# A change to a kernel

A Trainium2 kernel in Tile for eight cores. Each change is traced through the code before it is run; then its result is given, and at the end why.

## The inputs

From the reference program:

~~~python
kernel_name = 'mk_vit_tower_d1_tok_img768_r4_bc7ff5'
~~~

The reference program's inputs, by name, type and shape, before any split over the cores:

~~~text
x: bfloat16 [32, 3, 96, 96]
L0_tok_W: bfloat16 [192, 768]
L0_tok_b: bfloat16 [192]
L0_tok_ln_w: bfloat16 [192]
L0_tok_ln_b: bfloat16 [192]
L0_attn_ln_gamma: bfloat16 [192]
L0_attn_ln_beta: bfloat16 [192]
L0_attn_w_qkv: bfloat16 [2304, 192]
L0_attn_w_out: bfloat16 [192, 768]
L0_attn_b_out: bfloat16 [192]
L0_ffn_wr: bfloat16 [16, 192]
L0_ffn_w1: bfloat16 [16, 768, 192]
L0_ffn_b1: bfloat16 [16, 768]
L0_ffn_w2: bfloat16 [16, 192, 768]
L0_ffn_b2: bfloat16 [16, 192]
~~~

## The kernel

This version passes the check below.

~~~python
from contextlib import ExitStack
from concourse import bass, mybir
from concourse.masks import make_identity
F32 = mybir.dt.float32
BF = mybir.dt.bfloat16
HF = mybir.dt.float16
ALU = mybir.AluOpType
ACT = mybir.ActivationFunctionType
AX = mybir.AxisListType
GROUPS = [list(range(8))]
EIGHT = ("core_a", "core_b", "hbm")
EPS = 1e-5
def input_shard_spec():
    return {
        "x": (EIGHT, None, None, None),
        "L0_ffn_w1": (EIGHT, None, None),
        "L0_ffn_b1": (EIGHT, None),
        "L0_ffn_w2": (EIGHT, None, None),
    }
def kernel(tc, ins, outs):
    with ExitStack() as es:
        body(tc, ins, outs, es)
def body(tc, ins, outs, es):
    nc = tc.nc
    x, out = ins["x"], outs[0]
    V, S, G, T = nc.vector, nc.scalar, nc.gpsimd, nc.tensor
    pool = es.enter_context(tc.sbuf_pool(name="sb", bufs=1))
    psum = es.enter_context(tc.psum_pool(name="ps", bufs=7))
    psw = es.enter_context(tc.psum_pool(name="psw", bufs=1))
    es.enter_context(tc.manual_schedule())
    def sb(shape, dt, name):
        return pool.tile(shape, dt, name=name)
    def ps(name):
        return psum.tile([128, 512], F32, name=name, tag="ps")
    def psh(name, dt=HF):
        return psum.tile([128, 1024], dt, name=name, tag="ps")
    warm_in = sb([128, 256], HF, "warm_in")
    warm_out = psw.tile([128, 512], F32, name="warm_out")
    V.memset(warm_in[:], 0.0)
    def warm(k, n=256):
        for _ in range(k):
            T.matmul(warm_out[:, 0:n], warm_in[:, 0:128], warm_in[:, 0:n], start=True, stop=True)
    S.preload_act_table_set("natural_log_exp_and_others")
    xt = sb([72, 1536], BF, "xt")
    xflat = x[:, :, :, :].rearrange("n c (b r) w -> (n c b) (r w)", b=6)
    nc.sync.dma_start(out=xt[:], in_=xflat)
    wT = sb([128, 6, 192], BF, "wT")
    nc.sync.dma_start_transpose(out=wT[:], in_=ins["L0_tok_W"][:, :])
    ident = sb([128, 128], HF, "ident")
    make_identity(nc, ident[:])
    rows = sb([1, 192 + 224], BF, "rows")
    lnw = sb([72, 192], BF, "lnw")
    lnb = sb([72, 192], BF, "lnb")
    gb = sb([2, 192], BF, "gb")
    b1r = sb([12, 128], BF, "b1r")
    G.dma_start(out=rows[:, 0:192], in_=ins["L0_tok_b"][:].unsqueeze(0))
    G.dma_start(out=rows[:, 192:384], in_=ins["L0_attn_b_out"][:].unsqueeze(0))
    G.dma_start(out=lnw[:], in_=ins["L0_tok_ln_w"][:].partition_broadcast(72))
    G.dma_start(out=lnb[:], in_=ins["L0_tok_ln_b"][:].partition_broadcast(72))
    G.dma_start(out=gb[0:1, :], in_=ins["L0_attn_ln_gamma"][:].unsqueeze(0))
    G.dma_start(out=gb[1:2, :], in_=ins["L0_attn_ln_beta"][:].unsqueeze(0))
    G.dma_start(out=b1r[:], in_=ins["L0_ffn_b1"][:, :].flatten().rearrange("(p f) -> p f", p=12))
    wr = sb([16, 192], BF, "wr")
    woN = sb([128, 768], BF, "woN")
    woN2 = sb([64, 768], BF, "woN2")
    nc.sync.dma_start(out=wr[:], in_=ins["L0_ffn_wr"][:, :])
    nc.sync.dma_start(out=woN[:], in_=ins["L0_attn_w_out"][0:128, :])
    nc.sync.dma_start(out=woN2[:], in_=ins["L0_attn_w_out"][128:192, :])
    wqA = sb([128, 1, 2304], BF, "wqA")
    wqB = sb([128, 1, 2304], BF, "wqB")
    nc.sync.dma_start_transpose(out=wqA[:], in_=ins["L0_attn_w_qkv"][:, 0:128])
    nc.sync.dma_start_transpose(out=wqB[:], in_=ins["L0_attn_w_qkv"][:, 64:192])
    b2r = sb([16, 192], BF, "b2r")
    woT = sb([128, 6, 192], BF, "woT")
    nc.sync.dma_start_transpose(out=woT[:], in_=ins["L0_attn_w_out"][:, :])
    nc.sync.dma_start(out=b2r[:], in_=ins["L0_ffn_b2"][:, :])
    w1A = sb([128, 1, 1536], BF, "w1A")
    w1B = sb([128, 1, 1536], BF, "w1B")
    w1f = ins["L0_ffn_w1"][:, :, :].rearrange("e f d -> (e f) d")
    nc.sync.dma_start_transpose(out=w1A[:], in_=w1f[:, 0:128])
    nc.sync.dma_start_transpose(out=w1B[:], in_=w1f[:, 64:192])
    w2T = sb([128, 6, 384], BF, "w2T")
    nc.sync.dma_start_transpose(out=w2T[:], in_=ins["L0_ffn_w2"][:, :, :].rearrange("e d f -> (e d) f"))
    ones = sb([128, 128], HF, "ones")
    V.memset(ones[:], 1.0)
    epst = sb([72, 2], F32, "epst")
    V.memset(epst[:, 0:1], EPS)
    neg1 = sb([72, 1], F32, "neg1")
    V.memset(neg1[:], -1.0)
    V.memset(epst[:, 1:2], EPS * EPS)
    V.memset(rows[:, 384:416], 0.0)
    Vbd = sb([128, 4, 6, 2, 64], HF, "Vbd")
    P = [sb([128, 6, 2, 64], HF, f"P{a}") for a in range(2)]
    Q = sb([128, 6, 176], HF, "Q")
    K = sb([128, 6, 144], HF, "K")
    zT = sb([128, 2, 144], HF, "zT")
    V.memset(zT[0:64, 1, :], 0.0)
    V.memset(Q[:, :, 144:176], 0.0)
    V.memset(Vbd[:], 0.0)
    onesbd = sb([128, 2, 64], HF, "onesbd")
    V.memset(onesbd[:], 0.0)
    V.memset(onesbd[0:64, 0, :], 1.0)
    V.memset(onesbd[64:128, 1, :], 1.0)
    identf = sb([72, 72], F32, "identf")
    G.tensor_copy(identf[:], ident[:72, :72])
    for a in range(2):
        G.memset(P[a][:], 0.0)
    tri = sb([72, 72], HF, "tri")
    G.affine_select(out=tri[:], in_=ones[:72, :72], compare_op=ALU.is_gt, fill=0.0, base=0,
                    pattern=[[1, 72]], channel_multiplier=-1)
    iot = sb([72, 48], HF, "iot")
    G.iota(iot[:], pattern=[[1, 48]], base=-256, channel_multiplier=0, allow_small_or_imprecise_dtypes=True)
    send = [sb([128, 8, 2, 48], HF, f"send{l}") for l in range(2)]
    recv = [sb([128, 8, 2, 48], HF, f"recv{l}") for l in range(2)]
    for l in range(2):
        G.memset(send[l][0:64, :, 1, :], 0.0)
    xr = sb([72, 2, 6, 8, 16], BF, "xr")
    xT = sb([128, 2, 432], BF, "xT")
    identb = sb([72, 72], BF, "identb")
    V.tensor_copy(identb[:], ident[:72, :72])
    xv = xt[:].rearrange("p (h r w q) -> p h w r q", h=2, r=8, w=6, q=16)
    pts = []
    warm(10)
    for h in range(2):
        V.tensor_copy(xr[:, h], xv[:, h])
        pt = psh(f"xp{h}", BF)
        for w in range(6):
            c0 = ((w % 2) * 3 + w // 2) * 72
            T.transpose(pt[:, c0:c0 + 72], xr[:, h, w].rearrange("p r q -> p (r q)"), identb[:])
        pts.append(pt)
    for h in range(2):
        src = pts[h][:, 0:432].rearrange("p (k c b) -> p k c b", c=3, b=6)
        dst = xT[:, h, :].rearrange("p (k b c) -> p k c b", c=3, b=6)
        (V.tensor_copy if h == 0 else S.copy)(dst, src)
    wrs = sb([16, 2], F32, "wrs")
    wrc = sb([16, 192], F32, "wrc")
    V.reduce_sum(wrs[:, 0:1], wr[:], AX.X)
    V.tensor_scalar(wrs[:, 1:2], wrs[:, 0:1], 1.0 / 192, None, ALU.mult)
    V.tensor_scalar(wrc[:], wr[:], wrs[:, 1:2], None, ALU.subtract)
    warm(1)
    yp = [ps("yp0"), ps("yp1")]
    for g in range(2):
        T.matmul(yp[g][:72, 0:192], ones[0:1, :72], rows[:, 0:192], start=True, stop=False)
    for h in range(2):
        for g in range(2):
            for c in range(3):
                T.matmul(yp[g][:72, 0:192], xT[:, h, g * 216 + c:(g + 1) * 216:3], wT[:, c * 2 + h, :],
                         start=False, stop=(h == 1 and c == 2))
    pv = psh("pv", BF)
    T.transpose(pv[:, 0:2], gb[:, 0:128], identb[:2, :2])
    T.transpose(pv[:, 2:4], gb[:, 64:192], identb[:2, :2])
    T.transpose(pv[:, 4:16], b1r[:], identb[:12, :12])
    T.transpose(pv[:, 16:17], rows[:, 192:320], identb[:1, :1])
    T.transpose(pv[0:64, 18:19], rows[:, 320:384], identb[:1, :1])
    vec = sb([128, 20], F32, "vec")
    S.copy(vec[:, 0:17], pv[:, 0:17])
    S.copy(vec[0:64, 18:19], pv[0:64, 18:19])
    wp = ps("wp")
    T.transpose(wp[:, 0:16], wrc[:, 0:128], identf[:16, :16])
    T.transpose(wp[0:64, 16:32], wrc[:, 128:192], identf[:16, :16])
    wrT = sb([128, 2, 16], F32, "wrT")
    S.copy(wrT[:, 0, :], wp[:, 0:16])
    S.copy(wrT[0:64, 1, :], wp[0:64, 16:32])
    wrH = sb([128, 2, 2, 16], BF, "wrH")
    G.tensor_copy(wrH[:, 0, 0, :], wrT[:, 0, :])
    G.tensor_copy(wrH[0:64, 1, 0, :], wrT[0:64, 1, :])
    G.tensor_tensor(wrH[:, 0, 1, :], wrT[:, 0, :], wrH[:, 0, 0, :], ALU.subtract)
    G.tensor_tensor(wrH[0:64, 1, 1, :], wrT[0:64, 1, :], wrH[0:64, 1, 0, :], ALU.subtract)
    def stats(src, tag):
        st = sb([72, 6], F32, tag + "st")
        mv = sb([72, 2], F32, tag + "mv")
        V.bn_stats(st[:], src)
        V.bn_aggr(mv[:], st[:])
        return mv
    def rstd(mv, s1, k, tag):
        r = sb([72, 2], F32, tag + "rs")
        S.activation(r[:, 0:1], mv[:, 1:2], ACT.Ln, bias=epst[:, k:k + 1], scale=s1)
        S.activation(r[:, 1:2], r[:, 0:1], ACT.Exp, scale=-0.5)
        return r[:, 1:2]
    h0 = sb([72, 2, 192], F32, "h0")
    hw = sb([72, 2, 192], F32, "hw")
    z = sb([72, 2, 192], HF, "z")
    mv0 = [stats(yp[g][:72, 0:192], f"l0{g}") for g in range(2)]
    r0 = [rstd(mv0[g], 1.0, 0, f"l0{g}") for g in range(2)]
    for g in range(2):
        V.scalar_tensor_tensor(hw[:, g, :], yp[g][:72, 0:192], mv0[g][:, 0:1], lnw[:], ALU.subtract, ALU.mult)
    mv1, r1 = [], []
    for g in range(2):
        V.scalar_tensor_tensor(h0[:, g, :], hw[:, g, :], r0[g], lnb[:], ALU.mult, ALU.add)
        mv1.append(stats(h0[:, g, :], f"l1{g}"))
        r1.append(rstd(mv1[g], 1.0 + EPS, 1, f"l1{g}"))
    for g in range(2):
        V.tensor_scalar(z[:, g, :], h0[:, g, :], mv1[g][:, 0:1], r1[g], ALU.subtract, ALU.mult)
    hp = ps("hp")
    warm(4)
    pw = ps("pw")
    for t in range(6):
        o = pw[:, t * 32:(t + 1) * 32]
        T.matmul(o, woN[:, t * 128:(t + 1) * 128], wrH[:, 0].rearrange("p k e -> p (k e)"), start=True, stop=False)
        T.matmul(o, woN2[:, t * 128:(t + 1) * 128], wrH[0:64, 1].rearrange("p k e -> p (k e)"), start=False, stop=True)
    for g in range(2):
        T.transpose(hp[:, g * 72:(g + 1) * 72], h0[:, g, 0:128], identf[:])
        T.transpose(hp[0:64, 144 + g * 72:144 + (g + 1) * 72], h0[:, g, 128:192], identf[:])
        warm(3)
    wps = sb([128, 6, 2, 16], F32, "wps")
    S.copy(wps[:], pw[:, 0:192].rearrange("p (t k e) -> p t k e", t=6, k=2))
    woX = sb([128, 6, 224], BF, "woX")
    wpf = sb([128, 6, 16], F32, "wpf")
    G.tensor_tensor(wpf[:], wps[:, :, 0, :], wps[:, :, 1, :], ALU.add)
    G.tensor_copy(woX[:, :, 192:208], wpf[:])
    G.tensor_tensor(woX[:, :, 208:224], wpf[:], woX[:, :, 192:208], ALU.subtract)
    G.tensor_copy(woX[:, :, 0:192], woT[:])
    h0T = sb([128, 2, 144], F32, "h0T")
    zp = [psh("zp0"), psh("zp1")]
    for g in range(2):
        for s in range(2):
            T.transpose(zp[s][:, g * 72:(g + 1) * 72], z[:, g, s * 64:s * 64 + 128], ident[:72, :72])
        warm(3 if g == 0 else 2)
    for s in range(2):
        lo = 64 * s
        src = zp[s][lo:128, 0:144].rearrange("p (k n b) -> p k n b", n=4, b=6)
        dst = zT[lo:128, s, :].rearrange("p (n k b) -> p k n b", n=4, b=6)
        sc, bi = vec[lo:128, 2 * s:2 * s + 1], vec[lo:128, 2 * s + 1:2 * s + 2]
        if s == 0:
            V.tensor_scalar(dst, src, sc, bi, ALU.mult, ALU.add)
        else:
            S.activation(dst, src, ACT.Identity, scale=sc, bias=bi)
    wqs = [wqA[:, 0, :], wqB[:, 0, :]]
    for t0 in range(0, 6, 3):
        for which, dst in ((0, Q), (1, K)):
            pq = ps("pq")
            for t in range(3):
                c0 = which * 768 + (t0 + t) * 128
                for s in range(2):
                    T.matmul(pq[:, t * 144:(t + 1) * 144], wqs[s][:, c0:c0 + 128], zT[:, s, :], start=(s == 0), stop=(s == 1))
            src = pq[:, 0:432].rearrange("p (t c) -> p t c", t=3)
            if which == 0:
                S.copy(dst[:, t0:t0 + 3, 0:144], src)
            else:
                V.tensor_copy(dst[:, t0:t0 + 3, :], src)
    pvv = [None] * 4
    def vmm(n):
        pvv[n] = ps("pvv")
        for s in range(2):
            for hh in range(2):
                T.matmul(pvv[n][hh * 64:hh * 64 + 36, 0:384], zT[:, s, n * 36:n * 36 + 36],
                         wqs[s][:, 1536:2304].rearrange("c (t h d) -> c h t d", t=6, h=2)[:, hh],
                         start=(s == 0), stop=(s == 1))
    def vcopy(E, n, hh):
        r = slice(hh * 64, hh * 64 + 36)
        E(Vbd[r, n, :, hh, :], pvv[n][r, 0:384].rearrange("p (t d) -> p t d", t=6))
    vmm(0)
    Sp = [[ps(f"S{A}{hh}") for hh in range(2)] for A in range(2)]
    for A in range(2):
        for t in range(6):
            for a in range(2):
                for hh in range(2):
                    n = 2 * A + a
                    T.matmul(Sp[A][hh][a * 64:a * 64 + 64, t * 36:t * 36 + 36],
                             Q[hh * 64:hh * 64 + 64, t, n * 36:n * 36 + 64],
                             K[hh * 64:hh * 64 + 64, t, n * 36:n * 36 + 36], start=True, stop=True)
    vmm(1)
    vcopy(S.copy, 0, 0)
    vcopy(S.copy, 0, 1)
    S.activation(h0T[:, 0, :], hp[:, 0:144], ACT.Identity, bias=vec[:, 16:17])
    S.activation(h0T[0:64, 1, :], hp[0:64, 144:288], ACT.Identity, bias=vec[0:64, 18:19])
    mx = [sb([128, 2, 6], F32, f"mx{A}") for A in range(2)]
    E = [sb([128, 2, 6, 36], F32, f"E{A}") for A in range(2)]
    for A in range(2):
        sv = [Sp[A][hh][:, 0:216].rearrange("p (t s) -> p t s", t=6) for hh in range(2)]
        for hh in range(2):
            V.reduce_max(mx[A][:, hh, :], sv[hh], AX.X)
        for hh in range(2):
            V.tensor_tensor(E[A][:, hh], sv[hh], mx[A][:, hh, :].unsqueeze(2).to_broadcast([128, 6, 36]), ALU.subtract)
    vmm(2)
    vmm(3)
    vcopy(S.copy, 1, 0)
    OT = sb([128, 6, 2, 3, 4, 6], HF, "OT")
    PT = [sb([128, 6, 2, 36], HF, f"PTs{A}") for A in range(2)]
    rd = [sb([128, 432], F32, f"rd{A}") for A in range(2)]
    pt, po, pd = [None] * 2, [None] * 2, [None] * 2
    def expo(A):
        S.activation(P[A][:, :, :, 0:36].rearrange("p t h s -> p h t s"), E[A][:], ACT.Exp, scale=0.125)
    def ptr(A):
        pt[A] = psh(f"PT{A}")
        for t in range(6):
            T.transpose(pt[A][:, t * 128:(t + 1) * 128], P[A][:, t].rearrange("p h s -> p (h s)"), ident[:])
        S.copy(PT[A][:], pt[A][:, 0:768].rearrange("p (t a s) -> p t a s", t=6, a=2)[:, :, :, 0:36])
    def sums(A):
        pd[A] = ps(f"D{A}")
        T.matmul(pd[A][:, 0:432], onesbd[:].rearrange("p h d -> p (h d)"), PT[A][:].rearrange("p t a s -> p (t a s)"), start=True, stop=True)
    def recip(A):
        S.activation(rd[A][:], pd[A][:, 0:432], ACT.Ln)
        S.activation(rd[A][:], rd[A][:], ACT.Exp, scale=-1.0)
    def av(A):
        po[A] = ps(f"O{A}")
        for t in range(6):
            for a in range(2):
                T.matmul(po[A][:, t * 72 + a * 36: t * 72 + a * 36 + 36],
                         Vbd[:, 2 * A + a, t].rearrange("p h d -> p (h d)"), PT[A][:, t, a, :], start=True, stop=True)
    def ot(A):
        for a in range(2):
            o = po[A][:, 0:432].rearrange("p (t a k b) -> p t a k b", t=6, a=2, k=6)[:, :, a]
            d = rd[A][:].rearrange("p (t a k b) -> p t a k b", t=6, a=2, k=6)[:, :, a]
            V.tensor_tensor(OT[:, :, :, :, 2 * A + a, :].rearrange("p t g w b -> p t (g w) b"), o, d, ALU.mult)
    pj = [None] * 2
    expo(0)
    vcopy(S.copy, 1, 1)
    warm(2)
    ptr(0)
    expo(1)
    warm(2)
    sums(0)
    recip(0)
    ptr(1)
    for n in (2, 3):
        for hh in range(2):
            vcopy(V.tensor_copy, n, hh)
    av(0)
    ot(0)
    sums(1)
    recip(1)
    av(1)
    ot(1)
    pj = [ps("pj0"), ps("pj1")]
    for g in range(2):
        o = pj[g][:72, 0:224]
        T.matmul(o, ones[0:1, :72], rows[:, 192:416], start=True, stop=False)
        T.matmul(pj[g][:72, 192:208], h0T[:, 0, g * 72:(g + 1) * 72], wrT[:, 0, :], start=False, stop=False)
        T.matmul(pj[g][:72, 192:208], h0T[0:64, 1, g * 72:(g + 1) * 72], wrT[0:64, 1, :], start=False, stop=False)
    warm(4)
    for g in range(2):
        o = pj[g][:72, 0:224]
        for t in range(6):
            T.matmul(o, OT[:, t, g].rearrange("p w n b -> p (w n b)"), woX[:, t, :], start=False, stop=(t == 5))
    lg = sb([72, 2, 16], F32, "lg")
    lgm = sb([72, 2, 16], F32, "lgm")
    m8 = sb([72, 2, 8], F32, "m8")
    M = sb([72, 2, 16], HF, "M")
    h1 = sb([72, 2, 192], F32, "h1")
    xb = sb([72, 2, 192], HF, "xb")
    nmu = sb([72, 2], F32, "nmu")
    nb = sb([72, 2], F32, "nb")
    ex = sb([72, 2, 16], F32, "ex")
    ssum = sb([72, 2], F32, "ssum")
    pp = ps("pp")
    pos = sb([72, 2, 16], HF, "pos")
    def lg_(g):
        V.reduce_sum(lg[:, g, :], pj[g][:72, 192:224].rearrange("p (k e) -> p e k", k=2), AX.X)
    def h1_(g):
        V.tensor_tensor(h1[:, g, :], h0[:, g, :], pj[g][:72, 0:192], ALU.add)
    def mask_(g):
        V.tensor_scalar(M[:, g, :], lg[:, g, :], m8[:, g, 1:2], None, ALU.is_ge)
    st2 = [sb([72, 6], F32, f"st2{g}") for g in range(2)]
    mv2 = [sb([72, 2], F32, f"mv2{g}") for g in range(2)]
    r2 = [None] * 2
    def norm_(g):
        G.tensor_tensor(nmu[:, g:g + 1], mv2[g][:, 0:1], neg1[:], ALU.mult)
        G.tensor_tensor(lgm[:, g, :], lg[:, g, :], m8[:, g, 0:1].to_broadcast([72, 16]), ALU.subtract)
        r2[g] = rstd(mv2[g], 1.0, 0, f"l2{g}")
        S.activation(nb[:, g:g + 1], nmu[:, g:g + 1], ACT.Identity, scale=r2[g])
        S.activation(xb[:, g, :], h1[:, g, :], ACT.Identity, scale=r2[g], bias=nb[:, g:g + 1])
    lg_(0)
    h1_(0)
    V.max(m8[:, 0, :], lg[:, 0, :])
    V.bn_stats(st2[0][:], h1[:, 0, :])
    mask_(0)
    V.bn_aggr(mv2[0][:], st2[0][:])
    norm_(0)
    T.matmul(pp[:72, 0:16], tri[:], M[:, 0, :], start=True, stop=True)
    T.matmul(pp[:72, 16:32], ones[:72, :72], M[:, 0, :], start=True, stop=False)
    warm(3)
    h1_(1)
    lg_(1)
    V.bn_stats(st2[1][:], h1[:, 1, :])
    V.max(m8[:, 1, :], lg[:, 1, :])
    V.bn_aggr(mv2[1][:], st2[1][:])
    mask_(1)
    norm_(1)
    for g in range(2):
        S.activation(ex[:, g, :], lgm[:, g, :], ACT.Exp, scale=r2[g], accum_out=ssum[:, g:g + 1])
    T.matmul(pp[:72, 16:32], tri[:], M[:, 1, :], start=False, stop=True)
    warm(6)
    V.scalar_tensor_tensor(pos[:], M[:], -256.0, pp[:72, 0:32].rearrange("p (g e) -> p g e", g=2), ALU.mult, ALU.add)
    OH = sb([72, 2, 2, 3, 8, 16], HF, "OH")
    def onehot(E, g, l):
        a = pos[:, g, :].rearrange("p (j l) -> p l j", l=2)[:, l].unsqueeze(1).unsqueeze(3).to_broadcast([72, 3, 8, 16])
        b = iot[:].rearrange("p (t q) -> p t q", t=3).unsqueeze(2).to_broadcast([72, 3, 8, 16])
        E.tensor_tensor(OH[:, g, l], a, b, ALU.is_equal)
    for l in range(2):
        for g in range(2):
            onehot(V, g, l)
    base = sb([72, 2, 192], F32, "base")
    pd_ = []
    for l in range(2):
        for s in range(2):
            pg = ps("pg")
            pd_.append(pg)
            for g in range(2):
                T.matmul(pg[:, 0:384], xb[:, g, s * 64:s * 64 + 128], OH[:, g, l].rearrange("p t j q -> p j t q"),
                         start=(g == 0), stop=(g == 1))
            lo = 64 * s
            src = pg[lo:128, 0:384].rearrange("p (j c) -> p j c", j=8)
            if (l, s) == (0, 0):
                S.copy(send[l][lo:128, :, s, :], src)
                S.preload_act_table(ACT.Gelu)
            else:
                V.tensor_copy(send[l][lo:128, :, s, :], src)
    with tc.collective(replica_groups=GROUPS, shared_outs=[recv[0][:], recv[1][:]], sems=2) as cc:
        ns = []
        for l in range(2):
            ns.append(cc.remote_dma_broadcast_einops(
                recv[l][:].rearrange("p r s c -> p r (s c)"), send[l][:].rearrange("p r s c -> p r (s c)"),
                remote_sem=cc.sems[l], rearrange="R P S F -> S P R F"))
        for l in range(2):
            cc.wait_inc(cc.sems[l], ns[l], acquire=[recv[l][:]])
    warm(8)
    gate = sb([72, 2, 16], HF, "gate")
    V.reciprocal(ssum[:], ssum[:])
    for g in range(2):
        V.scalar_tensor_tensor(gate[:, g, :], ex[:, g, :], ssum[:, g:g + 1], M[:, g, :], ALU.mult, ALU.mult)
    OG = sb([72, 2, 2, 3, 8, 16], HF, "OG")
    for g in range(2):
        for l in range(2):
            a = gate[:, g, :].rearrange("p (j l) -> p l j", l=2)[:, l].unsqueeze(1).unsqueeze(3).to_broadcast([72, 3, 8, 16])
            V.tensor_tensor(OG[:, g, l], OH[:, g, l], a, ALU.mult)
    G.tensor_tensor(base[:], h1[:], xb[:], ALU.add)
    pgt = [psh("pgt0"), psh("pgt1")]
    GT = sb([128, 2, 6, 72], HF, "GT")
    gT = sb([16, 144], HF, "gT")
    def gate_transposes():
        for g in range(2):
            for q in range(6):
                l, t = divmod(q, 3)
                T.transpose(pgt[g][:, q * 72:(q + 1) * 72], OG[:, g, l, t].rearrange("p j q -> p (j q)"), ident[:72, :72])
            T.transpose(pgt[g][:16, 432:504], gate[:, g, :], ident[:72, :72])
            E = S.copy if g == 0 else V.tensor_copy
            E(GT[:, g].rearrange("p q c -> p (q c)"), pgt[g][:, 0:432])
            E(gT[:, g * 72:(g + 1) * 72], pgt[g][:16, 432:504])
    back = [sb([128, 3, 192], BF, f"back{l}") for l in range(2)]
    ysend = [sb([128, 3, 192], BF, f"ysend{l}") for l in range(2)]
    hid = sb([128, 2, 6, 3, 8, 16], BF, "hid")
    w1s = [w1A, w1B]
    def ffn1(l, m):
        ph = ps("ph")
        f0 = l * 768 + m * 128
        for s in range(2):
            T.matmul(ph[:, 0:384], w1s[s][:, 0, f0:f0 + 128], recv[l][:, :, s, :], start=(s == 0), stop=(s == 1))
        S.activation(hid[:, l, m].rearrange("p t r q -> p r t q"), ph[:, 0:384].rearrange("p (r t q) -> p r t q", r=8, t=3),
                     ACT.Gelu, bias=vec[:, 4 + l * 6 + m:5 + l * 6 + m])
    def ffn2(l, t):
        py = ps("py")
        for m in range(6):
            T.matmul(py[:, 0:192], hid[:, l, m, t].rearrange("p r q -> p (r q)"), w2T[:, m, l * 192:(l + 1) * 192],
                     start=(m == 0), stop=(m == 5))
        V.tensor_copy(ysend[l][:, t, :], py[:, 0:192])
    for m in range(6):
        ffn1(0, m)
    for m in range(6):
        ffn1(1, m)
        if m % 2 == 1:
            ffn2(0, m // 2)
    for t in range(3):
        ffn2(1, t)
    gate_transposes()
    with tc.collective(replica_groups=GROUPS, shared_outs=[back[0][:], back[1][:]], sems=2) as cc:
        ns = []
        for l in range(2):
            ns.append(cc.remote_dma_broadcast_einops(
                back[l][:].rearrange("p t d -> p (t d)"), ysend[l][:].rearrange("p t d -> p (t d)"),
                remote_sem=cc.sems[l], rearrange="R (S p) f -> S (R p) f", sizes=dict(p=16)))
        for l in range(2):
            cc.wait_inc(cc.sems[l], ns[l], acquire=[back[l][:]])
    pc = [ps("pc0"), ps("pc1")]
    for g in range(2):
        T.matmul(pc[g][:72, 0:192], gT[:, g * 72:(g + 1) * 72], b2r[:], start=True, stop=False)
    for l in range(2):
        for g in range(2):
            for t in range(3):
                T.matmul(pc[g][:72, 0:192], GT[:, g, l * 3 + t, :], back[l][:, t, :], start=False, stop=(l == 1 and t == 2))
    fin = sb([72, 2, 192], BF, "fin")
    for g in range(2):
        V.tensor_tensor(fin[:, g, :], base[:, g, :], pc[g][:72, 0:192], ALU.add)
    every = sb([72, 8, 384], BF, "every")
    with tc.collective(replica_groups=GROUPS, shared_outs=[every[:]], sems=1) as cc:
        n = cc.remote_dma_broadcast_einops(every[:], fin[:].rearrange("p g d -> p (g d)"), remote_sem=cc.sems[0], repeat="R p f -> S p R f")
        cc.wait_inc(cc.sems[0], n, acquire=[every[:]])
    o = out[:, :, :].rearrange("(r n) (b w g) d -> w (n b) r (g d)", r=8, b=6, w=3)
    for w in range(3):
        nc.sync.dma_start(out=o[w], in_=every[w * 24:(w + 1) * 24])
~~~

## The check

Each version is built for the chip and then run in the instruction-level simulator with its race detector on. The run must end, and the outputs must be finite and agree with the reference within bounds. A version can fail by a data race, a semaphore race, a deadlock, NaN or inf, wrong values, a read of memory that it has not written, or a refusal by the build. The simulator fills memory that was never written with NaN and refuses most reads of bytes that still belong to an earlier tile. Tile gives a tile its slot at its first write; tiles of one tag take their slots in the order in which the code first writes them, while other ready work may be reordered; a deadlock over slots is found when the kernel is built. The race detector takes semaphore waits and drains, with what follows from them, as order. Queue order serves between TensorE's matmuls and transposes, except in the row-tile case below; on another engine it does not order a compute instruction's write after an earlier compute instruction's read, whatever the distance. It also counts as data races, when nothing orders them, two engines on one PSUM bank and 32-partition quadrant, reads included; two matmuls from different row tiles of one tiling mode into one bank and quadrant; and two Pool instructions in which different Q7 cores both read or both write the same 16 partitions, the cores being counted from each operand's start partition. A wait on an engine's compute instruction covers its earlier compute instructions. Most reads of SBUF or PSUM bytes last written under another tensor's name are refused, padding included.

## Change 1, to the kernel above

~~~diff
--- before.py
+++ after.py
@@ -13,9 +13,6 @@
 def input_shard_spec():
     return {
         "x": (EIGHT, None, None, None),
-        "L0_ffn_w1": (EIGHT, None, None),
-        "L0_ffn_b1": (EIGHT, None),
-        "L0_ffn_w2": (EIGHT, None, None),
     }
 def kernel(tc, ins, outs):
     with ExitStack() as es:
@@ -59,7 +56,9 @@
     G.dma_start(out=lnb[:], in_=ins["L0_tok_ln_b"][:].partition_broadcast(72))
     G.dma_start(out=gb[0:1, :], in_=ins["L0_attn_ln_gamma"][:].unsqueeze(0))
     G.dma_start(out=gb[1:2, :], in_=ins["L0_attn_ln_beta"][:].unsqueeze(0))
-    G.dma_start(out=b1r[:], in_=ins["L0_ffn_b1"][:, :].flatten().rearrange("(p f) -> p f", p=12))
+    gpid = G.partition_id()
+    b1f = ins["L0_ffn_b1"][:, :].flatten().rearrange("(p f) -> p f", f=128)
+    G.dma_start(out=b1r[:], in_=b1f[bass.ds(gpid * 12, 12), :])
     wr = sb([16, 192], BF, "wr")
     woN = sb([128, 768], BF, "woN")
     woN2 = sb([64, 768], BF, "woN2")
@@ -77,10 +76,12 @@
     w1A = sb([128, 1, 1536], BF, "w1A")
     w1B = sb([128, 1, 1536], BF, "w1B")
     w1f = ins["L0_ffn_w1"][:, :, :].rearrange("e f d -> (e f) d")
-    nc.sync.dma_start_transpose(out=w1A[:], in_=w1f[:, 0:128])
-    nc.sync.dma_start_transpose(out=w1B[:], in_=w1f[:, 64:192])
+    w2f = ins["L0_ffn_w2"][:, :, :].rearrange("e d f -> (e d) f")
+    pid = nc.sync.partition_id()
+    nc.sync.dma_start_transpose(out=w1A[:], in_=w1f[bass.ds(pid * 1536, 1536), 0:128])
+    nc.sync.dma_start_transpose(out=w1B[:], in_=w1f[bass.ds(pid * 1536, 1536), 64:192])
     w2T = sb([128, 6, 384], BF, "w2T")
-    nc.sync.dma_start_transpose(out=w2T[:], in_=ins["L0_ffn_w2"][:, :, :].rearrange("e d f -> (e d) f"))
+    nc.sync.dma_start_transpose(out=w2T[:], in_=w2f[bass.ds(pid * 384, 384), :])
     ones = sb([128, 128], HF, "ones")
     V.memset(ones[:], 1.0)
     epst = sb([72, 2], F32, "epst")
@@ -381,6 +382,8 @@
         S.activation(ex[:, g, :], lgm[:, g, :], ACT.Exp, scale=r2[g], accum_out=ssum[:, g:g + 1])
     T.matmul(pp[:72, 16:32], tri[:], M[:, 1, :], start=False, stop=True)
     warm(6)
+    T.matmul(pp[:1, 32:48], ones[:72, 0:1], M[:, 0, :], start=True, stop=False)
+    T.matmul(pp[:1, 32:48], ones[:72, 0:1], M[:, 1, :], start=False, stop=True)
     V.scalar_tensor_tensor(pos[:], M[:], -256.0, pp[:72, 0:32].rearrange("p (g e) -> p g e", g=2), ALU.mult, ALU.add)
     OH = sb([72, 2, 2, 3, 8, 16], HF, "OH")
     def onehot(E, g, l):
@@ -419,6 +422,13 @@
     V.reciprocal(ssum[:], ssum[:])
     for g in range(2):
         V.scalar_tensor_tensor(gate[:, g, :], ex[:, g, :], ssum[:, g:g + 1], M[:, g, :], ALU.mult, ALU.mult)
+    cnt = sb([1, 2], F32, "cnt")
+    cnti = sb([1, 1], mybir.dt.int32, "cnti")
+    gov = sb([72, 2, 16], F32, "gov")
+    V.reduce_max(cnt[:, 0:1], pp[:1, 32:48], AX.X)
+    V.tensor_copy(cnti[:], cnt[:, 0:1])
+    V.tensor_scalar(gov[:], pos[:], float(48 - 256), None, ALU.is_ge)
+    V.tensor_tensor(gov[:], gov[:], gate[:], ALU.mult)
     OG = sb([72, 2, 2, 3, 8, 16], HF, "OG")
     for g in range(2):
         for l in range(2):
@@ -478,6 +488,9 @@
         for g in range(2):
             for t in range(3):
                 T.matmul(pc[g][:72, 0:192], GT[:, g, l * 3 + t, :], back[l][:, t, :], start=False, stop=(l == 1 and t == 2))
+    over = nc.values_load(cnti[0:1, 0:1], min_val=0, max_val=144)
+    with tc.If(over > 48):
+        overflow(tc, ins, locals())
     fin = sb([72, 2, 192], BF, "fin")
     for g in range(2):
         V.tensor_tensor(fin[:, g, :], base[:, g, :], pc[g][:72, 0:192], ALU.add)
@@ -488,3 +501,57 @@
     o = out[:, :, :].rearrange("(r n) (b w g) d -> w (n b) r (g d)", r=8, b=6, w=3)
     for w in range(3):
         nc.sync.dma_start(out=o[w], in_=every[w * 24:(w + 1) * 24])
+def overflow(tc, ins, L):
+    nc = tc.nc
+    V, S, T = nc.vector, nc.scalar, nc.tensor
+    sb, ps, psh, ident, xb, gov, base = (L[k] for k in ("sb", "ps", "psh", "ident", "xb", "gov", "base"))
+    xo = sb([128, 2, 144], HF, "xo")
+    px = [psh("px0"), psh("px1")]
+    for g in range(2):
+        T.transpose(px[0][:, g * 72:(g + 1) * 72], xb[:, g, 0:128], ident[:72, :72])
+        T.transpose(px[1][0:64, g * 72:(g + 1) * 72], xb[:, g, 128:192], ident[:72, :72])
+    V.tensor_copy(xo[:, 0, :], px[0][:, 0:144])
+    V.tensor_copy(xo[0:64, 1, :], px[1][0:64, 0:144])
+    n1 = sb([128, 6, 192], BF, "n1")
+    n1h = sb([128, 6, 192], HF, "n1h")
+    n2 = sb([96, 2, 768], BF, "n2")
+    n2h = sb([96, 2, 768], HF, "n2h")
+    nb1 = sb([6, 128], BF, "nb1")
+    nb1h = sb([6, 128], HF, "nb1h")
+    b1c = sb([128, 6], F32, "b1c")
+    f1 = sb([128, 2, 768], BF, "f1")
+    f2 = sb([128, 6, 192], BF, "f2")
+    ho = sb([128, 6, 144], BF, "ho")
+    yo = sb([72, 2, 192], F32, "yo")
+    for e in range(16):
+        nc.sync.dma_start(out=n1[:], in_=ins["L0_ffn_w1"][e, :, :].rearrange("(m p) d -> p m d", p=128))
+        nc.sync.dma_start(out=n2[:], in_=ins["L0_ffn_w2"][e, :, :].rearrange("(s p) f -> p s f", p=96))
+        nc.sync.dma_start(out=nb1[:], in_=ins["L0_ffn_b1"][e, :].rearrange("(m p) -> m p", p=128))
+        V.tensor_copy(n1h[:], n1[:])
+        V.tensor_copy(n2h[:], n2[:])
+        V.tensor_copy(nb1h[:], nb1[:])
+        p0, p1 = psh("p0"), psh("p1")
+        for m in range(6):
+            T.transpose(p0[:, m * 128:(m + 1) * 128], n1h[:, m, 0:128], ident[:])
+            T.transpose(p1[0:64, m * 128:(m + 1) * 128], n1h[:, m, 128:192], ident[:])
+        V.tensor_copy(f1[:, 0, :], p0[:, 0:768])
+        V.tensor_copy(f1[0:64, 1, :], p1[0:64, 0:768])
+        pb = psh("pb")
+        T.transpose(pb[:, 0:6], nb1h[:], ident[:6, :6])
+        V.tensor_copy(b1c[:], pb[:, 0:6])
+        for h in range(2):
+            p2 = psh("p2")
+            for m in range(6):
+                T.transpose(p2[:, m * 96:(m + 1) * 96], n2h[:, h, m * 128:(m + 1) * 128], ident[:96, :96])
+            V.tensor_copy(f2[:, :, h * 96:(h + 1) * 96], p2[:, 0:576].rearrange("p (m d) -> p m d", m=6))
+        for m in range(6):
+            ph = ps("pho")
+            T.matmul(ph[:, 0:144], f1[:, 0, m * 128:(m + 1) * 128], xo[:, 0, :], start=True, stop=False)
+            T.matmul(ph[:, 0:144], f1[0:64, 1, m * 128:(m + 1) * 128], xo[0:64, 1, :], start=False, stop=True)
+            S.activation(ho[:, m, :], ph[:, 0:144], ACT.Gelu, bias=b1c[:, m:m + 1])
+        for g in range(2):
+            py = ps("pyo")
+            for m in range(6):
+                T.matmul(py[:72, 0:192], ho[:, m, g * 72:(g + 1) * 72], f2[:, m, :], start=(m == 0), stop=(m == 5))
+            V.tensor_scalar(yo[:, g, :], py[:72, 0:192], gov[:, g, e:e + 1], None, ALU.mult)
+            V.tensor_tensor(base[:, g, :], base[:, g, :], yo[:, g, :], ALU.add)
~~~

### Trace

**Step 1. Hunks in order.**
- `input_shard_spec` loses the three FFN entries, so each core sees full `L0_ffn_w1`, `L0_ffn_b1`, `L0_ffn_w2`.
- `b1r` is loaded from 12 rows at `gpid * 12`.
- `w1A`, `w1B`, `w2T` are transposed from rows at `pid * 1536` and `pid * 384`.
- Two matmuls write `pp[:1, 32:48]`, in a bank of tag `ps`.
- `cnt`, `cnti`, `gov` are new SBUF tiles, and `pp` is now read after the first collective.
- `nc.values_load` and `tc.If(over > 48)` come between the `pc` matmuls and `fin`.
- `overflow` adds eleven SBUF tiles, PSUM tiles of tag `ps`, 48 DMAs, and updates of `base`.

**Step 2. Do the sliced weights equal the former shards?** `for e in range(16)` indexes 16 experts, and `w1A` holds 1536 = 2 × 768 rows per core. `w1f` is then [12288, 192]. Core 0 takes rows 0 to 1535, core 3 takes 4608 to 6143, core 7 takes 10752 to 12287, and 7 × 1536 + 1536 = 12288 stays inside. `w2f` is [3072, 768]; core 7 takes 2688 to 3071. `b1f` has 12288 / 128 = 96 rows; core 7 takes 84 to 95. Row counts and destination shapes equal the old ones, so `[128, 1, 1536]` and `[128, 6, 384]` still fit. Column slices 0:128 and 64:192 are unchanged.

**Step 3. Legality of the dynamic source.** Each register belongs to the engine that issues: `gpid` from `G` for a Pool DMA, `pid` from `nc.sync` for the transposes. The transposes stay on one HWDGE queue with 2-byte data and SBUF destinations, as the Trainium skill's DMA page requires, and no second transposing stream appears. The Trainium skill does not say whether a register-held DRAM offset is allowed on a transpose; nothing printed forbids it. This remains a residual risk rather than a finding.

**Step 4. Does the new `start=True` damage `pp`?** Before it, `pp[:72, 0:16]` is a closed group, and `pp[:72, 16:32]` was opened with `ones` × `M[:, 0]` and closed by `tri` × `M[:, 1]` with `stop=True`. The new group follows that close in TensorE order. The Trainium skill's PSUM page states that `first_mm` clears bits over bank × quadrant but not data, so columns 0:32 keep their sums and no later matmul accumulates there. The second new matmul sees the bits for columns 32:48 set by the first and adds. Both contract over 72 partitions starting at 0, so they share one row tile with each other and with the earlier ones.

**Step 5. Could the `pos` read collide with those matmuls on the bank?** They are traced before `V.scalar_tensor_tensor(pos[:], ...)`. Tile serializes two engines on the same bank of one tensor, so VectorE waits for the last matmul. `V.reduce_max(cnt[:, 0:1], pp[:1, 32:48], AX.X)` is a second VectorE read of a finished bank, with one PSUM input. No other write to `pp` follows.

**Step 6. Does holding `pp` longer starve the seven slots?** From `pp` onward the live tiles are `pj0`, `pj1` (read by `lg_`, `h1_`), `pp`, and four `pg`: at most 7. `pj` is finished before `pos`. The next first writes are `ph`; `pgt` comes only in `gate_transposes`. `reduce_max` needs only `pp`, and sits on VectorE after the `send` copies and the gate arithmetic, none of which needs an `ffn1` result. So `pp` is released before `ph` could run out for good; no cycle forms.

**Step 7. Count and `gov` values.** `cnt` is the maximum over 16 experts of the number of local tokens, at most 144, exact in fp32; `cnti` converts it and `max_val=144` fits. `pos` is position − 256 for a chosen token and `iot` spans −256 to −209, so position 47 matches and position 48 gives −208 = `float(48 - 256)`. An unchosen token has `pos` ≥ 0 and also passes `is_ge`, but `gate` contains the factor `M`, so the product is 0. `gov` is therefore the gate of exactly the dropped pairs.

**Step 8. The overflow arithmetic.** `n1[p, m, d]` is w1 row m·128 + p. Transposing 128 × 128 and 128 × 64 blocks gives `f1[d, f]`, with `f1[0:64, 1]` holding d 128 to 191. `xo` has the same split, so rows 64:128 of slot 1 are neither written nor read. `n2[p, s, f]` is output row s·96 + p; each [96, 128] transpose fills `p2` columns m·96 to m·96 + 95, last 480 to 575, and lands in `f2[:, :, h*96:...]`. `py` is token × 192. `b2` is absent here, but `gT` × `b2r` already carries the full gate. Each expert e = 0, 7, 15 uses `gov[:, g, e:e + 1]`, a [72, 1] fp32 scalar. The result is consistent.

**Step 9. Operands inside the branch.** Transposes are HF in, HF out; runs of 72, 128, 96 and 6 columns are even, so the 2-byte pair rule holds. VectorE evacuates PSUM to SBUF. GpSimd is not used. `S.activation` uses Gelu with a per-partition fp32 bias. Mixed BF by HF matmuls occur in `f1` by `xo`, both 16-bit. The 64-row contraction after a 128-row one is a different tiling size in queue order.

**Step 10. Slots inside the branch: do `pc0` and `pc1`, held for `fin`, deadlock it?** They pin two of seven. If slots rotated in a strict ring, a later tile would meet `pc0`'s slot. But the base code keeps `hp` live through `zp0`, `zp1`, four `pq` and the first `pvv`; with a ring of seven, that `pvv` would need a slot before `hp`'s readers, which follow the `vcopy` of that same `pvv`. The passing kernel would deadlock, so slots come from a free pool. The branch's live set is at most about `p0`, `p1`, `pb`, `p2`, `pho`, each drained by a reader issued before the next needs it. Five suffice.

**Step 11. Ordering across the branch.** `cnti` is written by VectorE and read by `values_load`; `base` is written by GpSimd, updated in the branch, then read by `fin`. All are Tile-tracked accesses. `n1`, `n2`, `nb1` are reloaded each trip after their `tensor_copy` readers, also tracked. The cores may take different branches, but no collective sits inside, so the last collective only waits longer. With 144 × 2 / 16 = 18 tokens per expert on average, the branch is probably not entered; how drawn values lie is not printed.

**Step 12. Space and names.** The branch adds about 20 KiB per partition; the rest is roughly half of the 208 KiB. `locals()` includes `sb`, `ps`, `psh`, `ident`, `xb`, `gov`, `base`, all bound before the call.

**Step 13. Weighing.** No step reached a failure. The riskiest new access is the late `reduce_max` on `pp[:1, 32:48]`, closed by the two matmuls traced before `pos` and by the free slots of Step 6. What stays open is builder behaviour: `tc.If` under `manual_schedule` and dynamic transposes. The forecast is a pass.

Verdict before the run: it passes the check (chance of passing: 75 in 100).

### Result

The version deadlocked.

~~~text
concourse.bass_interp.DeadlockException: Deadlock detected!
Tile px0_840 (needed by I-838, BassTileConditionalBlock from kernel.py::492) is waiting for a slot of tag 'ps' of pool 'ps' (bufs=7); only 2 of that tag's slots are held (by pc0_808, pc1_809), but this control-flow block can't start until as many are free as its body uses.
If the tiles on a line above must be live at the same time, raise bufs= for their tag or give some of them another tag.
Core 0, ins I-2188, InstTensorTensor from kernel.py::496 deadlocked waiting for instruction I-2177, InstTensorTensor from kernel.py::557 to complete in instruction I-2188
Core 0, ins I-2188, InstTensorTensor from kernel.py::496 deadlocked waiting for instruction I-838, BassTileConditionalBlock from kernel.py::492 to start in instruction I-2188
Core 0, ins I-2189, InstTensorTensor from kernel.py::496 deadlocked waiting for instruction I-2186, InstTensorTensor from kernel.py::557 to complete in instruction I-2189
Core 0, ins I-2189, InstTensorTensor from kernel.py::496 deadlocked waiting for instruction I-2188, InstTensorTensor from kernel.py::496 to start in instruction I-2189
Core 0, ins I-2191, InstRemoteDMABroadcastHostgenTriggerAnt from kernel.py::498 deadlocked waiting for instruction I-838, BassTileConditionalBlock from kernel.py::492 to start in instruction I-2191
Core 0, ins I-2192, InstRegisterAlu from kernel.py::498 deadlocked waiting for instruction I-2191, InstRemoteDMABroadcastHostgenTriggerAnt from kernel.py::498 to start in instruction I-2192
Core 0, ins I-2193, InstRemoteDMABroadcastHostgenTriggerAnt from kernel.py::499 deadlocked waiting for instruction I-2189, InstTensorTensor from kernel.py::496 to complete in instruction I-2193
Core 0, ins I-2193, InstRemoteDMABroadcastHostgenTriggerAnt from kernel.py::499 deadlocked waiting for instruction I-2191, InstRemoteDMABroadcastHostgenTriggerAnt from kernel.py::498 to complete in instruction I-2193
[cut]
~~~

## Trying a fix

The message says that `px0`, the first tile of the conditional block, waits for a slot of tag `ps`: two of the seven are held, by `pc0` and `pc1`, and the block cannot start until as many are free as its body uses. Five are therefore too few, contrary to Step 10. Both tiles are written before `with tc.If(over > 48):` and last read after it, by the `fin` adds. Those adds wait for the block and for its updates of `base`, so the block waits for slots that only its successors release. The added `tc.If` set this off. The printed lines on `fin` and the sends follow from it; the rest is cut. A repair can end both lifetimes before the block. Adding `pc` into fp32 `base` there needs no new tile and keeps the overflow sum.

~~~diff
--- before.py
+++ after.py
@@ -489,4 +489,6 @@
             for t in range(3):
                 T.matmul(pc[g][:72, 0:192], GT[:, g, l * 3 + t, :], back[l][:, t, :], start=False, stop=(l == 1 and t == 2))
+    for g in range(2):
+        V.tensor_tensor(base[:, g, :], base[:, g, :], pc[g][:72, 0:192], ALU.add)
     over = nc.values_load(cnti[0:1, 0:1], min_val=0, max_val=144)
     with tc.If(over > 48):
@@ -494,5 +496,5 @@
     fin = sb([72, 2, 192], BF, "fin")
     for g in range(2):
-        V.tensor_tensor(fin[:, g, :], base[:, g, :], pc[g][:72, 0:192], ALU.add)
+        V.tensor_copy(fin[:, g, :], base[:, g, :])
     every = sb([72, 8, 384], BF, "every")
     with tc.collective(replica_groups=GROUPS, shared_outs=[every[:]], sems=1) as cc:
~~~

The last readers of `pc0` and `pc1` now precede the block and depend on nothing in it, so all seven `ps` slots can be free at its start. `fin` reads only SBUF afterwards. The sum stays fp32 and is rounded to bf16 once, as before. No space is added. The deadlock may have hidden a fault in the branch body, the register-held transposes or the value load, which keeps some risk; a pass is still likelier. Chance of passing: 77 in 100.

The patched version passed the check.

The run confirms that ending the lifetimes of `pc0` and `pc1` before the block removes the deadlock, and that the values still agree within bounds; the patched version was not run on a chip. It does not show whether the drawn inputs enter the branch. The patch cures the fault for the check. It gives up the direct add into `fin` and takes two more VectorE instructions, one copy for each `g`. A separate SBUF tile for the `pc` sums would serve too.

## Why change 1 failed

The deciding rule is in the message: a control-flow block starts only when as many slots of a tag are free as its body uses. The demand is met as a whole, before the first instruction inside. Reuse within the body is part of what it uses: its 210 tiles of the tag (two `px` and 13 for each of 16 experts) passed through at most seven slots in the patched version. That reuse does not let the block start with fewer free slots than the body uses.

Before the change no conditional block stood between the `pc` matmuls and `fin`, so the adds needed only `base` and the finished sums, and no tile of the tag had to wait for them. How many slots the body uses is not printed: more than five follows from the failure, and at most seven from the pass.

On a chip. The build stops while the instructions are being ordered, so no program exists and nothing reaches a chip.

The trace in hindsight. Step 10 went wrong. It asked exactly the right question, saw that `pc0` and `pc1` "pin two of seven", and closed with "Five suffice". That assumed slots inside the branch are handed out one by one as readers drain, as in straight-line code. The free-pool argument from `hp` answered a different question: pool against ring, not how a block claims its slots. `overflow` names `px0`, `px1`, `p0`, `p1`, `pb`, `p2`, `pho` and `pyo` under that one tag, 13 tiles per expert besides the two `px`, so a fit in five was not established.

Step 11 noted that `base` is updated in the branch and then read by `fin`, without joining this to the two held tiles.

Step 1 counted eleven SBUF tiles in `overflow`; there are twelve. The dynamic transposes left open in Step 3 also stand in the patched version, which passed.

To carry over. When a change inserts a `tc.If` whose body allocates from a pool tag, list the tiles of that tag written before it and read after it, and check that the remaining slots cover all the body uses. A shortage becomes a cycle when the reader that would free a held tile must wait for the block. It may wait because it needs the block's result or because it is ordered behind the block. Both occur here: the message shows the first `fin` add waiting for the last update of `base[:, 0, :]` in the body to complete and for the block to start.
